# A change to a kernel

A Trainium2 kernel in raw Bass. Each change is traced through the code before it is run; then its result is given, and at the end why.

## The inputs

From the reference program:

~~~python
kernel_name = 'mk_gnn_preln_d4_gnn_r8_d888a6'
~~~

The reference program's inputs, by name, type and shape:

~~~text
x: float32 [6250, 256]
src: int32 [106250]
dst: int32 [106250]
edge_attr_64: float32 [106250, 64]
edge_weight: float32 [106250]
L0_gnn_fw1: float32 [256, 64]
L0_gnn_fb1: float32 [256]
L0_gnn_fw2: float32 [256, 256]
L0_gnn_fb2: float32 [256]
L0_gnn_w1: float32 [256, 256]
L0_gnn_w2: float32 [256, 256]
L0_gnn_b2: float32 [256]
L0_gnn_w3: float32 [256, 256]
L0_gnn_b3: float32 [256]
L1_gnn_W0: float32 [256, 256]
L1_gnn_att_src0: float32 [1, 8, 32]
L1_gnn_att_dst0: float32 [1, 8, 32]
L1_gnn_b0: float32 [256]
L1_gnn_W1: float32 [64, 256]
L1_gnn_att_src1: float32 [1, 1, 64]
L1_gnn_att_dst1: float32 [1, 1, 64]
L1_gnn_b1: float32 [64]
L2_gnn_W: float32 [256, 256]
L2_gnn_b: float32 [256]
L3_gnn_W1: float32 [256, 64]
L3_gnn_b1: float32 [64]
L3_gnn_g1: float32 [64]
L3_gnn_be1: float32 [64]
L3_gnn_W2: float32 [64, 2]
L3_gnn_b2: float32 [2]
L3_gnn_g2: float32 [2]
L3_gnn_be2: float32 [2]
L3_gnn_Wd: float32 [2, 256]
L3_gnn_bd: float32 [256]
~~~

## The kernel

This version passes the check below. Parts that the changes do not touch are left out, as marked.

~~~python
from contextlib import ExitStack, contextmanager
import concourse.bass as bass
from concourse import mybir
F32 = mybir.dt.float32
I32 = mybir.dt.int32
U32 = mybir.dt.uint32
U8 = mybir.dt.uint8
ALU = mybir.AluOpType
ACT = mybir.ActivationFunctionType
AX = mybir.AxisListType
P = 128
N = 6250
E = 106250
D = 256
KH = D // P
PLANES = KH + 1
# ... lines 17 to 21 left out
GT = 4
GROUPS = TILES // GT
NB = 4
ITERS = GROUPS // NB
CT = 4
CN = CT * P
# ... lines 28 to 30 left out
PEEL = 5
PAD_DST = 6300
NW = NP
HEADS = 8
# ... lines 35 to 45 left out
SEG = GT * NB
# ... lines 47 to 75 left out
class Chain:
    def __init__(self, eng, sem, base=0):
        self.eng, self.sem, self.base, self.n = eng, sem, base, 0
    def link(self, instruction):
        instruction.then_inc(self.sem, 1)
        self.n += 1
        self.eng.wait_ge(self.sem, self.base + self.n)
# ... lines 83 to 85 left out
class Phase:
# ... lines 87 to 97 left out
    def ps(self, name, cols, rows=P):
        return self.stack.enter_context(self.nc.psum_tensor(f"{self.tag}_{name}", [rows, cols], F32))
# ... lines 100 to 117 left out
    def __init__(self, base, pairs=None):
# ... lines 119 to 121 left out
def staggered(eng, step, lag, count=CHUNKS, peel=CHUNKS):
# ... lines 123 to 133 left out
    def __init__(self, base, turns=None):
# ... lines 135 to 137 left out
def in_turns(eng, step, lag, count):
    def outside(s):
        step(lambda j: Turn(s - j) if 0 <= s - j < count else None)
    peel = count % TURN
    for s in range(peel):
        outside(s)
    with eng.Fori(0, count // TURN) as turns:
        for q in range(TURN):
            step(lambda j: Turn(peel + q - j, turns))
    for s in range(count, count + lag):
        outside(s)
class Norm:
    def __init__(self, ph, shared, ring=2):
        self.ph, self.nc, self.shared, self.ring = ph, ph.nc, shared, ring
# ... lines 152 to 210 left out
def psum_pair(ph, name):
    ps = ph.ps(name, 2 * CT * D)
    return [ps[:, p * CT * D:(p + 1) * CT * D] for p in range(2)]
def wait_stored(eng, ph, stored, c, each=16):
# ... lines 215 to 235 left out
def constants(nc, dram, sh):
    with Phase(nc, "const") as ph:
# ... lines 238 to 243 left out
        with nc.Block() as block:
            @block.sync
            def _(sp):
                sp.dma_start(sh["src_sb"][:, :], dram["src_cols"][:, :]).then_inc(loaded, 16)
                sp.dma_start(sh["dst_sb"][:, :], dram["dst_cols"][:, :]).then_inc(loaded, 16)
# ... lines 249 to 251 left out
            def _(pool):
                nc.gpsimd.iota(iota_i[:, :], [[1, P]], base=0, channel_multiplier=0)
                nc.gpsimd.iota(part_i[:, :], [[0, 1]], base=0, channel_multiplier=1).then_inc(made, 1)
# ... lines 255 to 266 left out
                nc.vector.tensor_copy(sh["part"][:, :], part_i[:, :])
# ... lines 268 to 274 left out
def embed0(nc, dram, sh, acc):
    with Phase(nc, "n0") as ph:
# ... lines 277 to 292 left out
        with nc.Block() as block:
# ... lines 294 to 320 left out
            def _(dve):
# ... lines 322 to 331 left out
                def step(at):
                    if at(0) and isinstance(at(0).n, int) and at(0).n == 3:
                        penalties()
                    if at(0):
# ... lines 336 to 338 left out
                        if isinstance(c.n, int) and 0 < c.n < PEEL:
                            part = NW // (PEEL - 1)
                            nc.vector.memset(acc[:, :, (c.n - 1) * part:c.n * part], 0.0).then_inc(cleared, 1)
# ... lines 342 to 367 left out
def gather_all(nc, pool, ph, sh, table, rows, idx, used, per, idx_done, gathered):
    def indices(it, q):
        nc.gpsimd.tensor_copy(idx[q][:, :], sh["src_sb"][:, bass.ds(it * SEG, SEG)]).then_inc(idx_done, 1)
# ... lines 371 to 390 left out
def select_group(nc, sel, sh, g):
    col = sh["rel"][:, bass.ds(g * GT, GT)]
# ... lines 393 to 397 left out
class WindowBases:
    def __init__(self, eng, sh, tag, lag):
        self.eng, self.sh, self.lag, self.body = eng, sh, lag, None
        self.regs = [eng.alloc_register(f"{tag}_base{t}") for t in range(NB * GT)]
# ... lines 402 to 409 left out
    def load(self, tile, n):
        self.eng.load(self.regs[:n], self.sh["dst_sb"][0:1, bass.ds(tile, n)])
        return [self.eng.snap(r, min_val=0, max_val=PAD_DST) for r in self.regs[:n]]
# ... lines 413 to 421 left out
def edges_schnet(nc, dram, sh, acc):
    with Phase(nc, "l0") as ph:
# ... lines 424 to 441 left out
        psa = ph.ps("psa", 1024)
        S = ph.sem
# ... lines 444 to 457 left out
        added = S("added", GT)
        ph.begin()
        with nc.Block() as block:
            @block.sync
            def _(sp):
# ... lines 463 to 474 left out
                for w in range(2):
                    sp.dma_start(dram["pen_h"].rearrange("(t h) w e -> t h w e", h=HEADS)[:, :, w, :],
                                 dram["pen"][w, :, :].unsqueeze(1).to_broadcast([TILES, HEADS, P])).then_inc(pen_out, 16)
# ... lines 478 to 509 left out
            def _(dve):
                bases_of = WindowBases(dve, sh, "l0", 3)
# ... lines 512 to 535 left out
                def bias(it, b, h):
# ... lines 537 to 540 left out
                    nc.vector.tensor_tensor(msg[b % 2][:, 2 * h:2 * h + 2, :],
                                            psw[:, h * 512:(h + 1) * 512].rearrange("p (t n) -> p t n", n=D),
                                            fb2[:, :].unsqueeze(1).to_broadcast([P, 2, D]), ALU.add).then_inc(biased, 1)
# ... lines 544 to 550 left out
                def add(it, b, bases, t):
                    g = it * NB + b
                    if t % 2 == 0:
                        dve.wait_ge(win_done, 2 * g + t // 2 + 2 * NB + 1)
                    dve.wait_ge(added, GT * g + t + GT)
                    a = acc[:, :, bass.ds(bases[t], P)]
                    nc.vector.tensor_tensor(a, a, psa[:, t * D:(t + 1) * D].rearrange("p (k r) -> p k r", k=KH),
                                            ALU.add).then_inc(added, 1)
# ... lines 559 to 564 left out
                def step(it, b, first):
                    m, a = (None if first and b < k else back(it, b, k) for k in (2, 3))
                    bases = bases_of.step(it, b, first)
# ... lines 568 to 587 left out
                def tail(it):
                    for b in (NB - 2, NB - 1):
# ... lines 590 to 593 left out
                        bases = bases_of.group(it * NB + b - 1)
                        for t in range(GT):
                            add(it, b - 1, bases, t)
                    bases = bases_of.group(it * NB + NB - 1)
# ... lines 598 to 601 left out
            def _(pe):
# ... lines 603 to 628 left out
                def windows(it, b):
                    g = it * NB + b
                    pe.wait_ge(sel_done, g + 1)
                    for h in range(2):
                        pe.wait_ge(msg_done, 2 * g + h + 2 * NB + 1)
                        pe.wait_ge(added, GT * g + 2 * h + 2)
# ... lines 635 to 654 left out
def nodes_schnet(nc, dram, sh, acc):
    with Phase(nc, "n1") as ph:
# ... lines 657 to 667 left out
        S = ph.sem
# ... lines 669 to 682 left out
        with nc.Block() as block:
# ... lines 684 to 722 left out
            def _(act):
                act.preload_act_table_set(EXP_LN)
                def step(at):
                    if at(3):
# ... lines 727 to 729 left out
                        att_ps = nm.psT[c.p][:, 0:CT * 2 * HEADS].rearrange("p (t n) -> p t n", n=2 * HEADS)
                        nc.scalar.activation(O[c.p][:, :, D:D + HEADS], att_ps[:, :, 0:HEADS], ACT.Copy)
                        wait_stored(act, ph, a_stored, c)
                        nc.scalar.activation(A[c.p][:, :, :], att_ps, ACT.Copy).then_inc(a_done, 1)
# ... lines 734 to 751 left out
            def _(dve):
# ... lines 753 to 761 left out
                def softplus(c):
# ... lines 763 to 766 left out
                    for k in range(KH):
                        part = ssp[c.p][:, k, :]
# ... lines 769 to 771 left out
                def residual(c):
# ... lines 773 to 779 left out
                    nc.vector.tensor_tensor(nm.X[c.p][:, :, :], nm.X[c.p][:, :, :],
                                            b3[:, :].unsqueeze(1).to_broadcast([P, CT, D]), ALU.add).then_inc(x_done, 1)
                    dve.wait_ge(x_done, c.n + 1)
                    nm.statistics(dve, c)
                def table(c):
                    dve.wait_ge(mm_done, c.n + 3)
                    wait_stored(dve, ph, o_stored, c)
                    for k in range(2):
                        last = nc.vector.tensor_tensor(O[c.p][:, 2 * k:2 * k + 2, 0:D],
                                                       psO[c.p][:, k * 512:(k + 1) * 512].rearrange("p (t n) -> p t n", n=D),
                                                       gat_b[:, :].unsqueeze(1).to_broadcast([P, 2, D]), ALU.add)
# ... lines 791 to 802 left out
            def _(pe):
# ... lines 804 to 815 left out
                def hidden(c):
                    pe.wait_ge(y_added, c.n + 1)
                    for k in range(KH):
                        for f in range(KH):
                            last = nc.tensor.matmul(psO[c.p][:, k * CN:(k + 1) * CN], w2[:, f, k * P:(k + 1) * P],
                                                    acc[:, f, bass.ds(c.n * CN, CN)],
# ... lines 822 to 845 left out
                    if at(2):
                        tables(at(2), at(0))
                staggered(pe, step, 2)
def edges_gat(nc, dram, sh, acc):
    W2 = 2 * HEADS
# ... lines 851 to 856 stand in the diff
        pass_on, pass_back = ph.sb("pass_on", [HEADS, 2, TILES]), ph.sb("pass_back", [HEADS, TILES])
        rows = [ph.sb(f"rows{i}", [P, SEG, DW]) for i in range(RING)]
        sel = [ph.sb(f"sel{i}", [P, SEG, P]) for i in range(2)]
        wx = [ph.sb(f"wx{i}", [P, SEG * WC + P - WC]) for i in range(2)]
        win = [ph.sb(f"win{i}", [P, GT, W2]) for i in range(2 * NB)]
# ... lines 862 to 865 left out
        scan, full, both = ph.sb("scan", [P, 2, P]), ph.sb("full", [P, 2, P]), ph.sb("both", [P, P])
        tile_of, head_of = ph.sb("tile_of", [P, SEG]), ph.sb("head_of", [P, HEADS])
        head_t = ph.sb("head_t", [HEADS, P])
        minus0 = ph.sb("minus0", [P, 1])
        ends = ph.sb("ends", [P, 2, SEG])
        chain = ph.sb("chain", [HEADS, 2, SEG + 2])
        lanes, into = ph.sb("lanes", [P, 2, SEG]), ph.sb("into", [P, 2])
        logit = ph.sb("logit", [P, 2, SH])
        lrelu = [ph.sb(f"lrelu{i}", [P, 2, SH]) for i in range(2)]
        diff = [ph.sb(f"diff{i}", [P, SH]) for i in range(2)]
        att = [ph.sb(f"att{i}", [P, SH]) for i in range(2)]
# ... lines 877 to 886 stand in the diff
        acc_zero = S("acc_zero")
        loaded, setup, link_p = S("loaded"), S("setup"), S("link_p")
        gathered = [S(f"gathered{i}") for i in range(RING * NB)]
        win_in = [S(f"win_in{i}") for i in range(2 * NB)]
        pen_in = [S(f"pen_in{i}") for i in range(2)]
# ... lines 892 to 896 left out
        val_done = S("val_done", 2)
        scan_done, ends_done, ends_ps = S("scan_done"), S("ends_done"), S("ends_ps")
        first_done, carry_done, carry_ps = S("first_done"), S("carry_done", 1), S("carry_ps", 1)
        lane_done, into_done, full_done, both_done = S("lane_done", 1), S("into_done"), S("full_done"), S("both_done", 2)
        max_ps = S("max_ps", 1)
        sums_done, lrelu_done, logits = S("sums_done"), S("lrelu_done"), S("logits", 2)
        w_done = S("w_done")
        fall_ps, drop_done, alpha_done, scaled = S("fall_ps", 1), S("drop_done"), S("alpha_done"), S("scaled")
# ... lines 905 to 911 stand in the diff
               "prev": spare[0][:, 0:TILES].bitcast(I32), "next": spare[0][:, TILES:2 * TILES].bitcast(I32)}
        by_edge = lambda w: w[:, 0:SEG * WC].rearrange("p (t n) -> p t n", n=WC)
        ph.begin()
        with nc.Block() as block:
            @block.sync
            def _(sp):
# ... lines 918 to 921 left out
                regs = [sp.alloc_register(f"l1_row{t}") for t in range(GT)]
                def windows_of(c, b):
                    g = c.n * NB + b
                    hold(sp, ph, exp_in, g + 1)
                    for t, base in enumerate(window_bases(sp, regs, sh, g)):
                        sp.dma_start(win[c.p * NB + b][:, t, :], dram["att_tab"][bass.ds(base, P), :]
                                     ).then_inc(win_in[c.p * NB + b], 16)
                def step(at):
                    c = at(0)
                    hold(sp, ph, sel_t_done, (c.n + 1) * NB)
                    sp.dma_start(rel_b[c.p][:, :], dram["rel_row"][:, bass.ds(c.n * (NB * RUN), NB * RUN)].broadcast_to([P, NB * RUN])
                                 ).then_inc(rel_in[c.p], 16)
                    hold(sp, ph, both_done, c.n + 1)
                    sp.dma_start(pen[c.p][:, :, :], dram["pen_h"][bass.ds(c.n * SH, SH), :, :]).then_inc(pen_in[c.p], 16)
                    for b in range(NB):
                        windows_of(c, b)
                staggered(sp, step, 0, ITERS, 2)
            @block.gpsimd
            def _(pool):
                for n in range(ITERS):
                    r = n % RING
                    for b in range(NB):
                        pool.wait_ge(win_done, (n * NB + b + 1) * GT)
                        for t in range(GT):
                            j = b * GT + t
                            nc.gpsimd.indirect_dma_start(
                                out=rows[r][:, j, :], out_offset=None, in_=dram["tab1"][:, :],
                                in_offset=bass.IndirectOffsetOnAxis(ap=sh["src_sb"][:, n * SEG + j:n * SEG + j + 1].bitcast(U32),
# ... lines 950 to 952 left out
            def _(act):
                act.preload_act_table_set(EXP_LN)
                act.wait_ge(setup, 4)
                for k in range(PLANES):
                    last = nc.scalar.activation(acc[:, k, :], sh["iota"][:, 0:1].to_broadcast([P, NW]), ACT.Copy)
                last.then_inc(acc_zero, 1)
                def offset_t(c, b):
                    g = c.n * NB + b
                    if b == 0:
                        act.wait_ge(rel_in[c.p], c.k * 16 + 16)
                    act.wait_ge(exp_in, g + 3 + NB)
                    nc.scalar.activation(sel_t[b % 2][:, :], rel_b[c.p][:, b * RUN:(b + 1) * RUN], ACT.Abs,
                                         bias=minus[:, 0:1]).then_inc(off_t_done, 1)
                def select_t(c, b):
                    act.wait_ge(off_t_done, c.n * NB + b + 1)
                    nc.scalar.activation(sel_t[b % 2][:, :], sel_t[b % 2][:, :], ACT.Relu, scale=-1.0,
                                         bias=1.0).then_inc(sel_t_done, 1)
                def offset(c, b):
                    g = c.n * NB + b
                    act.wait_ge(win_done, (g + 1) * GT + (RING - 2) * NB * GT)
                    for t in range(GT):
                        last = nc.scalar.activation(sel[c.p][:, b * GT + t, :], sh["iota"][:, :], ACT.Abs, scale=-1.0,
                                                    bias=sh["rel"][:, bass.ds(g * GT + t, 1)])
                    last.then_inc(off_done, 1)
                def select(c, b):
                    act.wait_ge(off_done, c.n * NB + b + 1)
                    s = sel[c.p][:, b * GT:(b + 1) * GT, :].rearrange("p t e -> p (t e)")
                    nc.scalar.activation(s, s, ACT.Relu, scale=-1.0, bias=1.0).then_inc(sel_done, 1)
                def copy_att(c):
                    act.wait_ge(exp_in, c.n * NB + 3 * NB)
                    act.wait_ge(logits, c.n + 1)
                    nc.scalar.activation(att[c.p][:, :], att_ps, ACT.Copy).then_inc(att_done, 1)
                def weights(c):
                    act.wait_ge(logits, c.n + 3)
                    nc.scalar.activation(by_edge(wx[c.p])[:, :, 0:HEADS], diff[c.p][:, :].rearrange("p (t h) -> p t h", h=HEADS),
                                         ACT.Exp)
                    nc.scalar.activation(w_ps, diff[c.p][:, :], ACT.Exp).then_inc(w_done, 1)
                def shrink(c):
                    act.wait_ge(fall_ps, c.n + 2)
                    nc.scalar.activation(drop[:, :], psm[0:HEADS, fall_at:fall_at + 1], ACT.Relu,
                                         scale=-1.0).then_inc(drop_done, 1)
                    act.wait_ge(drop_done, c.n + 1)
                    if not (isinstance(c.n, int) and c.n == 0):
                        act.wait_ge(scaled, c.n)
                    act.wait_ge(alpha_ps, c.n + 1)
                    nc.scalar.activation(alpha[:, :], drop[:, :], ACT.Exp, scale=-1.0).then_inc(alpha_done, 1)
                def copy_src(c):
                    for b in range(NB):
                        act.wait_ge(gathered[c.r * NB + b], c.kr * 64 + 64)
                    act.wait_ge(logits, c.n + 1)
# ... lines 1003 to 1028 stand in the diff
                nc.vector.tensor_reduce(head_of[:, :], sh["ident"][:, :].rearrange("p (t h) -> p h t", h=HEADS), AX.X, ALU.add)
                nc.vector.tensor_copy(head_t[:, :].rearrange("h (t k) -> h t k", k=HEADS),
                                      sh["ident"][0:HEADS, 0:HEADS].unsqueeze(1).to_broadcast([HEADS, SEG, HEADS]))
                for k in range(KH):
                    per = HEADS // KH
                    nc.vector.tensor_copy(feat_t[:, k, :].rearrange("h (j n) -> h j n", n=HID),
                                          sh["ident"][0:HEADS, k * per:(k + 1) * per].unsqueeze(2).to_broadcast([HEADS, per, HID]))
                nc.vector.memset(chain[:, :, :], -BIG)
                nc.vector.memset(lrelu[1][:, :, :], 0.0)
                nc.vector.tensor_scalar(minus[:, :], sh["part"][:, :], -1.0, None, ALU.mult)
# ... lines 1039 to 1053 left out
                back = lambda a: a.rearrange("h (n t) -> h n t", t=SEG)
                nc.vector.tensor_tensor(back(pass_back[:, :])[:, :, ::-1], back(pass_on[:, 1, :]), back(one[:, :]),
                                        ALU.min).then_inc(setup, 1)
                nc.vector.tensor_tensor(is_last[:, :], sh["dst_sb"][:, :], next_c[:, :], ALU.not_equal).then_inc(setup, 1)
                dve.wait_ge(setup, 4)
                def tile_maxima(c):
                    dve.wait_ge(val_done, c.n + 3)
                    dve.wait_ge(pen_in[c.p], c.k * 16 + 16)
                    dve.wait_ge(both_done, c.n + 2)
                    nc.vector.tensor_tensor_scan(scan[:, 0, :], pen[c.p][:, 0, :], val_ps, -BIG, ALU.add, ALU.max)
                    nc.vector.tensor_tensor_scan(scan[:, 1, ::-1], pen[c.p][:, 1, ::-1], val_ps[:, ::-1],
# ... lines 1065 to 1067 left out
                    nc.vector.tensor_tensor(ends[:, :, :], tile_of[:, :].unsqueeze(1).to_broadcast([P, 2, SEG]),
                                            at_ends.unsqueeze(2).to_broadcast([P, 2, SEG]), ALU.mult).then_inc(ends_done, 1)
                def carries(c):
                    dve.wait_ge(ends_ps, c.n + 1)
                    dve.wait_ge(carry_ps, c.n + 1)
                    dve.wait_ge(carry_done, c.n + 1)
                    nc.vector.tensor_copy(chain[:, 0, 0:1], chain[:, 0, SEG:SEG + 1]).then_inc(first_done, 1)
                    dve.wait_ge(first_done, c.n + 1)
                    nc.vector.tensor_tensor_scan(chain[:, 0, 1:SEG + 1], pass_on[:, 0, bass.ds(c.n * SEG, SEG)],
                                                 psm[0:HEADS, ends_at:ends_at + SEG], chain[:, 0, 0:1], ALU.add, ALU.max)
                    nc.vector.tensor_tensor_scan(chain[:, 1, 0:SEG - 1][:, ::-1],
                                                 pass_back[:, bass.ds(c.n * SEG, SEG - 1)],
                                                 psm[0:HEADS, ends_at + SEG + 1:ends_at + 2 * SEG][:, ::-1],
                                                 -BIG, ALU.add, ALU.max).then_inc(carry_done, 1)
                def maxima(c):
                    dve.wait_ge(carry_ps, c.n + 2)
                    nc.vector.tensor_tensor(lanes[:, :, :], tile_of[:, :].unsqueeze(1).to_broadcast([P, 2, SEG]),
                                            psm[:, lanes_at:lanes_at + 2 * SEG].rearrange("p (w t) -> p w t", t=SEG),
# ... lines 1086 to 1089 left out
                    nc.vector.tensor_tensor_scan(full[:, 0, :], pen[c.p][:, 0, :], val_ps, into[:, 0:1], ALU.add, ALU.max)
                    nc.vector.tensor_tensor_scan(full[:, 1, ::-1], pen[c.p][:, 1, ::-1], val_ps[:, ::-1],
# ... lines 1092 to 1095 left out
                def logits_of(c):
# ... lines 1097 to 1100 left out
                    nc.vector.tensor_tensor(logit[:, 1, :], val_ps, att[c.p][:, :], ALU.add).then_inc(sums_done, 1)
                    nc.vector.tensor_tensor(by_edge(wx[c.p])[:, :, HEADS:W2], by_tile(val_ps),
                                            is_last[:, bass.ds(c.n * SEG, SEG)].unsqueeze(2).to_broadcast([P, SEG, HEADS]),
# ... lines 1104 to 1108 left out
                    dve.wait_ge(lrelu_done, c.n + 1)
                    nc.vector.tensor_tensor(diff[c.p][:, :], lrelu[c.p][:, 0, :], lrelu[c.p][:, 1, :],
                                            ALU.subtract).then_inc(logits, 1)
                def message(c, b):
                    part = slice(b * GT, (b + 1) * GT)
                    m = rows[c.r][:, part, 0:D].rearrange("p t (h n) -> p t h n", n=HID)
# ... lines 1115 to 1168 stand in the diff
                pe.wait_ge(setup, 1)
                def values(c):
                    pe.wait_ge(src_done, c.n + 1)
                    pe.wait_ge(logits, c.n + 2)
                    nc.tensor.transpose(val_ps, src_v[c.p][:, :], sh["ident"][:, :]).then_inc(val_done, 1)
                def tile_ends(c):
                    pe.wait_ge(ends_done, c.n + 1)
                    if not (isinstance(c.n, int) and c.n == 0):
                        pe.wait_ge(scaled, c.n)
                    pe.wait_ge(carry_done, c.n + 1)
                    nc.tensor.matmul(psm[0:HEADS, ends_at:ends_at + 2 * SEG], head_of[:, :],
                                     ends[:, :, :].rearrange("p w t -> p (w t)"), start=True, stop=True).then_inc(ends_ps, 1)
                def carry_lanes(c):
                    pe.wait_ge(carry_done, c.n + 2)
                    pe.wait_ge(lane_done, c.n + 1)
                    nc.tensor.matmul(psm[:, lanes_at:lanes_at + 2 * SEG].rearrange("p (w t) -> p w t", t=SEG), head_t[:, :],
                                     chain[:, :, 0:SEG], start=True, stop=True).then_inc(carry_ps, 1)
                def edge_maxima(c):
                    pe.wait_ge(both_done, c.n + 3)
                    nc.tensor.transpose(val_ps, both[:, :], sh["ident"][:, :]).then_inc(max_ps, 1)
                def falls(c):
                    pe.wait_ge(lrelu_done, c.n + 1)
                    if not (isinstance(c.n, int) and c.n == 0):
                        pe.wait_ge(drop_done, c.n)
                    out = psm[0:HEADS, fall_at:fall_at + 1]
                    nc.tensor.matmul(out, lrelu[1 - c.p][:, 1, (SEG - 1) * HEADS:SH], sh["ident"][:, P - 1:P],
                                     start=True, stop=False)
                    nc.tensor.matmul(out, lrelu[c.p][:, 1, 0:HEADS], minus0[:, :], start=False, stop=True).then_inc(fall_ps, 1)
                def spread(c):
                    pe.wait_ge(alpha_done, c.n + 1)
                    if not (isinstance(c.n, int) and c.n == 0):
                        pe.wait_ge(scaled, c.n)
                    for k in range(KH):
                        last = nc.tensor.matmul(psm[:, spread_at + k:spread_at + k + 1], feat_t[:, k, :], alpha[:, :],
                                                start=True, stop=True)
                    last.then_inc(alpha_ps, 1)
                def expand(c, b):
                    g = c.n * NB + b
                    pe.wait_ge(sel_t_done, g + 1 + 2 * NB)
                    pe.wait_ge(win_in[c.p * NB + b], c.k * 64 + 64)
                    if b == 0:
                        pe.wait_ge(att_done, c.n + 1)
                    for t in range(GT):
                        col = (b * GT + t) * HEADS
                        last = nc.tensor.matmul(att_ps[:, col:col + HEADS], sel_t[b % 2][:, t * P:(t + 1) * P],
                                                win[c.p * NB + b][:, t, HEADS:W2], start=True, stop=True)
                    last.then_inc(exp_in, 1)
                def windows(c, b):
                    g = c.n * NB + b
                    pe.wait_ge(sel_done, g + 1)
                    pe.wait_ge(msg_done, g + 1)
                    for t in range(GT):
# ... lines 1221 to 1254 stand in the diff
                    if m:
                        windows(m, 0)
                in_turns(pe, step, 2, ITERS)
def nodes_gat(nc, dram, sh, acc):
    W2 = 2 * HEADS
    DEEP = 3
    with Phase(nc, "n2") as ph:
# ... lines 1262 to 1270 left out
        ps = ph.ps("psU", DEEP * CT * D)
        psU = [ps[:, r * CT * D:(r + 1) * CT * D] for r in range(DEEP)]
        psd = ph.ps("psd", 1024)
        dd_of = lambda n: psd[:, n % 2 * 512:n % 2 * 512 + CT * W2].rearrange("p (t n) -> p t n", n=W2)
        S = ph.sem
# ... lines 1276 to 1292 left out
        with nc.Block() as block:
            @block.sync
            def _(sp):
                sp.dma_start(w[:, :, :], by_half(dram["mean_w"])).then_inc(w_in, 16)
                sp.dma_start(mean_b[:, :], on_all(dram["mean_b"], D)).then_inc(w_in, 16)
                sp.dma_start(dram["deg_row"][:, :], acc[W2:W2 + 1, KH, 0:NP]).then_inc(deg_out, 16)
# ... lines 1299 to 1458 left out
            def _(pe):
                pe.wait_ge(w_in, 32)
                def sums(n):
# ... lines 1462 to 1464 left out
                    for t in range(CT):
                        for k in range(KH):
                            col = t * D + k * P
# ... lines 1468 to 1493 left out
def edges_rows(nc, dram, sh, tag, table, width, acc, deep, degree):
# ... lines 1495 to 1504 left out
    with Phase(nc, tag) as ph:
# ... lines 1506 to 1510 left out
        deg_in, acc_zero, cols_done, cols_in = ph.sem("deg_in"), ph.sem("acc_zero"), ph.sem("cols_done"), ph.sem("cols_in")
        counted, ranked, rooted, spread, roots = (ph.sem(n) for n in ("counted", "ranked", "rooted", "spread", "roots"))
        psa = ph.ps("psa", deep * GT * wide)
        iota_ps = ph.ps("iota_ps", 512)[:, 0:P]
        S = ph.sem
# ... lines 1516 to 1522 left out
        added = S("added", deep * GT)
        by_tile = lambda g: psa[:, g % deep * GT * wide:(g % deep + 1) * GT * wide].rearrange("p (t n) -> p t n", n=wide)
        def fetch_rows(eng, h):
            regs = [eng.alloc_register(f"{tag}_row{h}{i}") for i in range(16)]
# ... lines 1527 to 1531 left out
            for i, g in enumerate(mine):
# ... lines 1533 to 1537 left out
                for j in range(0, P, 16):
                    eng.load(regs, src_r[0:1, h, i % 2, j:j + 16])
                    for k, reg in enumerate(regs):
                        row = eng.snap(reg, min_val=0, max_val=NP - 1)
                        eng.dma_start(own[h][i % 2][j + k:j + k + 1, :], table[bass.ds(row, 1), :]).then_inc(row_in[h][i % 2], 16)
        ph.begin()
        with nc.Block() as block:
# ... lines 1545 to 1551 left out
            def _(act):
                for k in range(KH):
                    last = nc.scalar.activation(acc[:, k, :], sh["iota"][:, 0:1].to_broadcast([P, NW]), ACT.Copy)
                last.then_inc(acc_zero, 1)
# ... lines 1556 to 1573 left out
            def _(dve):
                regs = [dve.alloc_register(f"{tag}_base{t}") for t in range(GT)]
                def select(g):
                    dve.wait_ge(win_done, g + 1)
                    col = sh["rel"][:, g * GT:(g + 1) * GT]
                    nc.vector.tensor_tensor(sel[g % ROWS][:, :, :], iota_ps.unsqueeze(1).to_broadcast([P, GT, P]),
                                            col.unsqueeze(2).to_broadcast([P, GT, P]), ALU.is_equal).then_inc(sel_done, 1)
                def add(g):
                    bases = window_bases(dve, regs, sh, g)
                    dve.wait_ge(win_done, g + ROWS + 1)
                    for t in range(GT):
                        dve.wait_ge(added, GT * (g + deep) + t)
                        if width == D:
                            a = acc[:, :, bass.ds(bases[t], P)]
                            p = by_tile(g)[:, t, :].rearrange("p (k r) -> p k r", k=KH)
                        else:
                            a = acc[:, bass.ds(bases[t], P)]
                            p = by_tile(g)[0:rows_n, t, :]
                        nc.vector.tensor_tensor(a, a, p, ALU.add).then_inc(added, 1)
                def degrees():
                    ch = Chain(dve, cols_done)
                    nc.vector.tensor_scalar(upto[:, :], sh["iota"][:, :], sh["part"][:, 0:1], None, ALU.is_ge).then_inc(cols_in, 1)
# ... lines 1596 to 1608 left out
                    dve.wait_ge(acc_zero, 1)
# ... lines 1610 to 1620 left out
            def _(pe):
# ... lines 1622 to 1624 left out
                nc.tensor.matmul(psa[:, NT:2 * NT], sh["ones"][:, :], deg_c[:, :], start=True, stop=True).then_inc(counted, 1)
# ... lines 1626 to 1636 left out
                for g in range(GROUPS):
# ... lines 1638 to 1643 left out
                    pe.wait_ge(added, GT * (g + 1))
# ... lines 1645 to 1650 left out
def edges_gcn(nc, dram, sh, acc, keep, one, cont, keep_long, long_row):
    DEEP, BUFS = 5, 3
# ... lines 1653 to 1655 left out
    SPANS = [-(-(-(-N // P) - j) // MIX) for j in range(MIX)]
# ... lines 1657 to 1666 left out
    with Phase(nc, "l3") as ph:
# ... lines 1668 to 1680 left out
        part = [ph.sb(f"part{i}", [P, SPANS[0], H3]) for i in range(2)]
        own = [[ph.sb(f"own{h}{q}", [P, H3]) for q in range(2)] for h in range(2)]
        src_r = ph.sb("src_r", [1, 2, 2, P], I32)
        psa = ph.ps("psa", DEEP * GT * P)
# ... lines 1685 to 1687 left out
        S = ph.sem
# ... lines 1689 to 1699 left out
        added = S("added", DEEP * GT)
        by_tile = lambda g: psa[:, g % DEEP * GT * P:(g % DEEP + 1) * GT * P].rearrange("p (t n) -> p t n", n=P)
        found_of = lambda n: found[:, n % 2 * 512:n % 2 * 512 + WIDE]
        def first_indices(eng, h):
            regs = [eng.alloc_register(f"l3_row{h}{i}") for i in range(16)]
# ... lines 1705 to 1709 left out
        def fetch_rows(eng, h, regs, i):
# ... lines 1711 to 1715 left out
            for j in range(0, P, 16):
                eng.load(regs, src_r[0:1, h, i % 2, j:j + 16])
                for k, reg in enumerate(regs):
                    row = eng.snap(reg, min_val=0, max_val=NP - 1)
                    eng.dma_start(own[h][i % 2][j + k:j + k + 1, :], table[bass.ds(row, 1), :]).then_inc(row_in[h][i % 2], 16)
        ph.begin()
        with nc.Block() as block_:
            @block_.sync
            def _(sp):
                sp.dma_start(runs[:, :], dram["src_runs"][:, :]).then_inc(runs_in, 16)
                regs = first_indices(sp, 0)
# ... lines 1727 to 1776 left out
            def _(act):
                act.dma_start(tabs[:, :, :], table.rearrange("(t p) n -> p t n", p=P)).then_inc(tabs_in, 16)
                regs = first_indices(act, 1)
# ... lines 1780 to 1792 left out
            def _(dve):
                regs = [dve.alloc_register(f"l3_base{t}") for t in range(GT)]
                def select(g):
                    dve.wait_ge(win_done, g + 1)
                    col = sh["rel"][:, g * GT:(g + 1) * GT]
                    nc.vector.tensor_tensor(sel[g % ROWS][:, :, :], iota_ps.unsqueeze(1).to_broadcast([P, GT, P]),
                                            col.unsqueeze(2).to_broadcast([P, GT, P]), ALU.is_equal).then_inc(sel_done, 1)
                def add(g):
                    bases = window_bases(dve, regs, sh, g)
                    dve.wait_ge(win_done, g + ROWS + 1)
                    for t in range(GT):
                        dve.wait_ge(added, GT * (g + DEEP) + t)
                        a = acc[:, bass.ds(bases[t], P)]
                        nc.vector.tensor_tensor(a, a, by_tile(g)[0:H3, t, :], ALU.add).then_inc(added, 1)
                def one_hots(n):
# ... lines 1808 to 1812 left out
                    nc.vector.tensor_tensor(hot[n % BUFS][:, :, :], row.unsqueeze(1).to_broadcast([P, MIX, P]),
                                            at_ps.unsqueeze(2).to_broadcast([P, MIX, P]), ALU.is_equal).then_inc(hot_done, 1)
# ... lines 1815 to 1881 left out
            def _(pe):
# ... lines 1883 to 1892 left out
                for g in range(GROUPS):
# ... lines 1894 to 1903 left out
                    pe.wait_ge(added, GT * (g + 1))
# ... lines 1905 to 1908 left out
def nodes_mean(nc, dram, sh, acc, acc3, inv, dinv_c):
    DEEP = 4
    with Phase(nc, "n3") as ph:
# ... lines 1912 to 1917 left out
        ps = ph.ps("psU", DEEP * CT * D)
        psU = [ps[:, r * CT * D:(r + 1) * CT * D] for r in range(DEEP)]
        S = ph.sem
# ... lines 1921 to 1934 left out
        with nc.Block() as block:
            @block.sync
            def _(sp):
                sp.dma_start(w[:, :, :], by_half(dram["gcn_w1"])).then_inc(w_in, 16)
                def load(n):
                    r = n % DEEP
                    after(sp, norm_done, n - DEEP + 1)
                    after(sp, x_stored[r], 16 * (n // DEEP))
                    sp.dma_start(X[r][:, :, :], node_rows(dram["x2"], n)).then_inc(x_in[r], 16)
# ... lines 1944 to 2038 left out
            def _(pe):
                pe.wait_ge(w_in, 16)
                def back(n):
                    after(pe, copied, n - DEEP + 1)
                    for t in range(CT):
                        for k in range(KH):
                            col = t * D + k * P
# ... lines 2046 to 2092 left out
def nodes_gcn(nc, dram, sh, dinv, acc3, acc4):
    with Phase(nc, "n4") as ph:
# ... lines 2095 to 2099 left out
        ps = ph.ps("ps", 1024)
        HC = CN // 2
        S = ph.sem
# ... lines 2103 to 2107 left out
        with nc.Block() as block:
# ... lines 2109 to 2124 left out
            def _(dve):
# ... lines 2126 to 2129 left out
                with dve.Fori(0, CHUNKS) as c:
                    for h in range(2):
                        dve.wait_ge(mm_done, c * 2 + h + 3)
                        col = bass.ds(c * CN + h * HC, HC)
# ... lines 2134 to 2144 left out
def edges_pairs(nc, dram, sh, acc4, last_edge, has, dinv_c, keep, one, cont, keep_long, long_row):
# ... lines 2146 to 2152 left out
    with Phase(nc, "l4") as ph:
# ... lines 2154 to 2181 left out
        S = ph.sem
# ... lines 2183 to 2188 left out
        ends_done, ends_ps, carry_done, carry_ps = S("ends_done"), S("ends_ps"), S("carry_done"), S("carry_ps")
# ... lines 2190 to 2197 left out
        with nc.Block() as block:
            @block.sync
            def _(sp):
                def load(it, q):
                    for buf, name in ((lo_b, "lo_row"), (hi_b, "hi_row")):
                        sp.dma_start(buf[q][:, :], dram[name][:, bass.ds(it * SP_N, SP_N)]
                                     .broadcast_to([P, SP_N])).then_inc(bytes_in[q], 16)
# ... lines 2205 to 2292 left out
            def _(dve):
                ch = Chain(dve, link)
                nc.vector.tensor_scalar(minus[:, :], sh["part"][:, :], -1.0, None, ALU.mult).then_inc(setup, 1)
# ... lines 2296 to 2308 left out
                    nc.vector.tensor_scalar(hot[b][:, :], lo_b[q][:, b * RUN:(b + 1) * RUN], sh["part"][:, 0:1], None,
                                            ALU.is_equal).then_inc(hot_dve, 1)
# ... lines 2311 to 2344 left out
                nc.vector.tensor_tensor(spread[:, :, :], at_run[:, :].unsqueeze(1).to_broadcast([P, QUADS, LANES]),
                                        scan[:, :, RUN - 1:RUN].to_broadcast([P, QUADS, LANES]), ALU.mult).then_inc(ends_done, 1)
                dve.wait_ge(ends_ps, 3)
                nc.vector.tensor_copy(col_t[:, :], psg[0:OC, RUN:RUN + P]).then_inc(carry_done, 1)
                ch.link(nc.vector.tensor_tensor_scan(total[:, :], one[:, :], psg[0:OC, 0:CHAIN], 0.0, ALU.mult, ALU.add))
                nc.vector.memset(carry[:, 0:1], 0.0)
                nc.vector.tensor_tensor(carry[:, 1:], cont[:, 1:], total[:, 0:CHAIN - 1], ALU.mult).then_inc(carry_done, 1)
# ... lines 2352 to 2372 left out
                ch.link(nc.vector.tensor_scalar(valid[:, full:full + 1, :], sh["part"][:, 0:1].unsqueeze(2).to_broadcast([P, 1, OC]),
                                                float(N % P), None, ALU.is_lt))
# ... lines 2375 to 2408 left out
            def _(pe):
# ... lines 2410 to 2437 left out
                pe.wait_ge(ends_done, 1)
# ... lines 2439 to 2443 left out
                pe.wait_ge(carry_done, 2)
# ... lines 2445 to 2485 left out
def bass_gnn_stack(nc, dram):
    with ExitStack() as ctx:
        def keep(name, shape, dtype=F32):
            return ctx.enter_context(nc.sbuf_tensor(name, shape, dtype))
        sh = {"ident": keep("ident", [P, P]), "iota": keep("iota", [P, P]), "ones": keep("ones", [P, P]),
              "eps": keep("eps", [P, 1]), "part": keep("part", [P, 1]), "pair": keep("pair", [P, 1]), "src_sb": keep("src_sb", [P, TILES], I32),
              "dst_sb": keep("dst_sb", [P, TILES], I32), "rel": keep("rel", [P, TILES])}
        constants(nc, dram, sh)
        with nc.sbuf_tensor("acc0", [P, KH, NW], F32) as acc:
# ... lines 2495 to 2497 left out
        with nc.sbuf_tensor("acc1", [P, PLANES, NW], F32) as acc:
            edges_gat(nc, dram, sh, acc)
            nodes_gat(nc, dram, sh, acc)
        with ExitStack() as last:
# ... lines 2502 to 2509 left out
            with nc.sbuf_tensor("dinv_r", [H3, NW], F32) as dinv_r, nc.sbuf_tensor("acc3", [H3, NW], F32) as acc3:
                with nc.sbuf_tensor("acc2", [P, KH, NW], F32) as acc:
# ... lines 2512 to 2560 left out
~~~

## The check

Each version is built for the chip and then run in the instruction-level simulator with its race detector on. The run must end, and the outputs must be finite and agree with the reference within bounds. A version can fail by a data race, a semaphore race, a deadlock, NaN or inf, wrong values, a read of memory that it has not written, or a refusal by the build. The simulator fills memory that was never written with NaN and refuses most reads of bytes that still belong to an earlier tile.

## Change 1, to the kernel above

~~~diff
--- before.py
+++ after.py
@@ -851,6 +851,8 @@
     WC = W2 + 1
     DW = D + HEADS
     SH = SEG * HEADS
+    DEEP = 6
+    EARLY = 2
     with Phase(nc, "l1") as ph:
         next_c = ph.sb("next_c", [P, TILES], I32)
         is_last = ph.sb("is_last", [P, TILES])
@@ -877,10 +879,11 @@
         src_v = [ph.sb(f"src_v{i}", [P, SH]) for i in range(2)]
         drop, alpha = ph.sb("drop", [HEADS, 1]), ph.sb("alpha", [HEADS, 1])
         feat_t = ph.sb("feat_t", [HEADS, KH, P])
-        att_ps = ph.ps("att_ps", 512)[:, 0:SH]
-        psm = ph.ps("psm", 512)
-        val_ps, w_ps = ph.ps("val_ps", 512)[:, 0:SH], ph.ps("w_ps", 512)[:, 0:SH]
-        psa = ph.ps("psa", GT * 512)
+        steps_ps = ph.ps("steps_ps", 512)
+        psm, val_ps, att_ps = (steps_ps[:, i * SH:(i + 1) * SH] for i in range(3))
+        w_ps = ph.ps("w_ps", 512)[:, 0:SH]
+        psa = ph.ps("psa", DEEP * 512)
+        bank_of = lambda c, b, t: (c.r * SEG + b * GT + t) % DEEP * 512
         ends_at, lanes_at, fall_at = 0, 2 * SEG, 4 * SEG
         spread_at = fall_at + 1
         S = ph.sem
@@ -905,7 +908,7 @@
         alpha_ps, src_done = S("alpha_ps", 1), S("src_done")
         msg_done = S("msg_done")
         win_done = S("win_done", RING * NB * GT)
-        added = S("added", GT)
+        added = S("added", DEEP)
         spare = [s[0:HEADS, :, :].rearrange("h t e -> h (t e)") for s in sel]
         one = spare[1][:, 0:TILES]
         row = {"first": ph.sb("row_first", [HEADS, TILES], I32), "last": spare[1][:, TILES:2 * TILES].bitcast(I32),
@@ -1003,26 +1006,30 @@
                     nc.scalar.activation(src_v[c.p][:, :].rearrange("p (t h) -> p t h", h=HEADS), rows[c.r][:, :, D:DW],
                                          ACT.Copy).then_inc(src_done, 1)
                 def step(at):
-                    c, m = at(0), at(1)
+                    n, c, m = at(0), at(1), at(2)
                     if m:
+                        copy_att(m)
                         copy_src(m)
-                        copy_att(m)
                     for b in range(NB):
-                        if c:
+                        if c and b >= EARLY:
                             offset_t(c, b)
                         if m:
                             offset(m, b)
-                        if c:
+                        if c and b >= EARLY:
                             select_t(c, b)
                         if m:
                             select(m, b)
+                    if n:
+                        for b in range(EARLY):
+                            offset_t(n, b)
+                            select_t(n, b)
                     if m:
                         weights(m)
                         shrink(m)
-                in_turns(act, step, 1, ITERS)
+                in_turns(act, step, 2, ITERS)
             @block.vector
             def _(dve):
-                regs = [dve.alloc_register(f"l1_base{t}") for t in range(SEG)]
+                regs = [[dve.alloc_register(f"l1_base{p}_{t}") for t in range(SEG)] for p in range(2)]
                 ch = Chain(dve, link_p)
                 eye = sh["ident"][:, :].rearrange("p (t h) -> p t h", h=HEADS)
                 nc.vector.tensor_reduce(tile_of[:, :], eye, AX.X, ALU.add)
@@ -1115,54 +1122,60 @@
                     w = w_ps.rearrange("p (t h) -> p t h", h=HEADS)[:, part, :]
                     nc.vector.tensor_tensor(m, m, w.unsqueeze(3).to_broadcast([P, GT, HEADS, HID]),
                                             ALU.mult).then_inc(msg_done, 1)
-                def bases_of(c):
-                    dve.load(regs, sh["dst_sb"][0:1, bass.ds(c.n * SEG, SEG)])
-                    return [dve.snap(r, min_val=0, max_val=PAD_DST) for r in regs]
-                def add(c, b, all_bases, rescale=False):
+                def load_bases(c):
+                    dve.load(regs[c.p], sh["dst_sb"][0:1, bass.ds(c.n * SEG, SEG)])
+                def base_of(c, j):
+                    return dve.snap(regs[c.p][j], min_val=0, max_val=PAD_DST)
+                def rescale(c):
+                    if isinstance(c.n, int) and c.n == 0:
+                        dve.wait_ge(acc_zero, 1)
+                    base = base_of(c, 0)
+                    dve.wait_ge(alpha_ps, c.n + 2)
+                    dve.wait_ge(added, c.n * SEG + DEEP)
+                    a = acc[:, 0:KH, bass.ds(base, 1)]
+                    nc.vector.tensor_tensor(a, a, psm[:, spread_at:spread_at + KH].unsqueeze(2), ALU.mult)
+                    a = acc[0:HEADS, KH, bass.ds(base, 1)]
+                    nc.vector.tensor_tensor(a, a, alpha[:, :], ALU.mult).then_inc(scaled, 1)
+                def add(c, b):
                     g = c.n * NB + b
-                    bases = all_bases[b * GT:(b + 1) * GT]
-                    if rescale and isinstance(c.n, int) and c.n == 0:
-                        dve.wait_ge(acc_zero, 1)
-                    if rescale:
-                        dve.wait_ge(alpha_ps, c.n + 2)
-                        dve.wait_ge(added, GT * (g + 1))
-                        a = acc[:, 0:KH, bass.ds(bases[0], 1)]
-                        nc.vector.tensor_tensor(a, a, psm[:, spread_at:spread_at + KH].unsqueeze(2), ALU.mult)
-                        a = acc[0:HEADS, KH, bass.ds(bases[0], 1)]
-                        nc.vector.tensor_tensor(a, a, alpha[:, :], ALU.mult).then_inc(scaled, 1)
+                    bases = [base_of(c, b * GT + t) for t in range(GT)]
+                    if b == 0:
                         dve.wait_ge(scaled, c.n + 1)
                     for t in range(GT):
                         dve.wait_ge(win_done, (g + RING * NB) * GT + t + 1)
-                        dve.wait_ge(added, (g + 1) * GT + t)
+                        dve.wait_ge(added, g * GT + t + DEEP)
                         a = acc[:, :, bass.ds(bases[t], P)]
-                        part = psa[:, t * 512:t * 512 + PLANES * P].rearrange("p (k c) -> p k c", c=P)
+                        at = bank_of(c, b, t)
+                        part = psa[:, at:at + PLANES * P].rearrange("p (k c) -> p k c", c=P)
                         nc.vector.tensor_tensor(a, a, part, ALU.add).then_inc(added, 1)
                 def step(at):
                     c, m, a = at(0), at(1), at(2)
+                    if a:
+                        rescale(a)
                     if m:
                         tile_maxima(m)
                     if a:
                         message(a, 1)
-                        bases = bases_of(a)
-                        add(a, 0, bases, True)
+                        add(a, 0)
                     if m:
                         carries(m)
                     if a:
                         message(a, 2)
-                        add(a, 1, bases)
+                        add(a, 1)
                     if m:
                         maxima(m)
                     if a:
                         message(a, 3)
                     if m:
+                        load_bases(m)
                         logits_of(m)
                     if a:
-                        add(a, 2, bases)
+                        add(a, 2)
                     if m:
                         dve.wait_ge(w_done, m.n + 1)
                         message(m, 0)
                     if a:
-                        add(a, 3, bases)
+                        add(a, 3)
                 in_turns(dve, step, 2, ITERS)
             @block.tensor
             def _(pe):
@@ -1221,34 +1234,36 @@
                         j = b * GT + t
                         pe.wait_ge(added, g * GT + t + 1)
                         for k in range(PLANES):
-                            col = t * 512 + k * P
+                            col = bank_of(c, b, t) + k * P
                             left = rows[c.r][:, j, k * P:(k + 1) * P] if k < KH else wx[c.p][:, j * WC:j * WC + P]
                             last = nc.tensor.matmul(psa[:, col:col + P], left, sel[c.p][:, j, :], start=True, stop=True)
                         last.then_inc(win_done, 1)
                 def step(at):
                     c, m, a = at(0), at(1), at(2)
+                    if m:
+                        pe.wait_ge(ends_done, m.n + 1)
                     if c:
                         expand(c, 0)
+                        expand(c, 1)
                     if m:
                         tile_ends(m)
                     if a:
                         windows(a, 1)
+                    if m:
+                        pe.wait_ge(carry_done, m.n + 2)
                     if c:
-                        expand(c, 1)
+                        expand(c, 2)
+                        expand(c, 3)
                     if m:
                         carry_lanes(m)
                     if a:
                         windows(a, 2)
-                    if c:
-                        expand(c, 2)
                     if m:
                         edge_maxima(m)
-                        falls(m)
                     if a:
                         windows(a, 3)
-                    if c:
-                        expand(c, 3)
                     if m:
+                        falls(m)
                         spread(m)
                     if c:
                         values(c)
~~~

### Trace

1. Hunks in order:
   - DEEP=6 and EARLY=2 are added.
   - PSUM: psm, val_ps and att_ps become 128-column slices of one bank, `steps_ps`. w_ps keeps a bank, and psa grows from 4 to 6 banks with a rotating `bank_of`.
   - `added` gets base 6.
   - ACT: the lag becomes 2, copy_att goes ahead of copy_src, and offset_t/select_t for b<2 run a step earlier.
   - DVE: there are two register sets, rescale is split off and moved ahead of tile_maxima, and load_bases runs before logits_of.
   - PE: waits on ends_done and carry_done are added, expands are paired, and falls moves after windows(a,3).

2. Space. One bank for `steps_ps`, one for w_ps and six for psa make 8 banks, the whole PSUM. SH = 16*8 = 128, so psm uses columns 0..127 of `steps_ps`: ends 0..31, lanes 32..63, fall 64, spread 65..66. val_ps is 128..255 and att_ps is 256..383. Nothing overlaps in bytes.

3. psa rotation. Does `bank_of` match the semaphores? The bank is (r*16 + j) % 6 with c.r = n % RING. RING is left out. If 16*RING is no multiple of 6, the ring wrap puts two tiles less than 6 apart in one bank. With RING=3, 48 % 6 = 0, and consecutive tiles rotate cleanly. `rows` has RING buffers and `offset` uses (RING-2)*16 as slack, which fits 3, though the value is not printed. PE for tile j waits `added >= g*4+t+1`; with base 6 that means tile index-6 was added. The first six tiles pass at once. Tile 6 waits for 7, the add of tile 0. DVE's wait g*4+t+6 means every earlier add is complete. These counts agree.

4. Registers. `load_bases(m)` fills regs[m.p], while add(a,2) and add(a,3) still use regs[a.p]; m = a+1 gives the other parity. rescale(a) in the next step reads the set loaded for it. The first load is for n=0 in step 1 and its first use is in step 2. This closes.

5. Deadlock. PE step s has c=s, m=s-1, a=s-2. PE waits for ends_done(m) before expand(c,0). DVE reaches tile_maxima(m) after rescale(a), which needs spread(a) from PE step s-1, and after values(m), also from step s-1. ACT's copy_att(m), needed by expand(c,0) if att_done has base 1, opens ACT step s+1 and needs only expand(m,3). offset_t(c,2) needs expand(c,0), which sel_t from ACT step s feeds. The wait on carry_done(m) is fed by tile_ends(m), which is issued earlier on PE, and by add(a,0), whose windows(a,0) ended PE step s-1. No cycle appears.

6. The shared bank, PE writes against DVE reads inside a step.
   - expand(c,0) and expand(c,1) come after ends_done(m), so rescale(a) and the tile_maxima scans have finished. tile_ends(m) follows on PE, and DVE's next read, in carries, waits for ends_ps.
   - expand(c,2) and expand(c,3) wait for carry_done(m), so the carries read is over. maxima waits for carry_ps.
   - edge_maxima waits for both_done(m), after maxima.
   - falls waits for lrelu_done(m), after the val_ps reads that are printed in logits_of.

   These close. The added waits are exactly bank ordering for the merged slices.

7. The shared bank, ACT reads. shrink(m) reads psm fall after fall_ps. The next PE write, spread(m), waits for `alpha_done, c.n + 1`, which ACT posts after the drop read. That closes. The next ACT instruction is `copy_att(c)`, at the head of the following ACT step, and it reads att_ps in the same bank. Its waits are `exp_in, c.n * NB + 3 * NB` and `logits, c.n + 1`. From the sel_t reuse, offset_t(g) waits for exp_in g+7, the expand of g-2, so exp_in has base 8. copy_att(c) therefore waits for expand(c,3), which PE issued before carry_lanes(m), falls(m) and spread(m). logits has base 2, so c+1 means logits(c-2), a step ago. Both are met when shrink(m) ends.

8. Numbers, with m=4 and c=5. PE has done expand(5,3) and falls(4) and sits at spread(4), waiting for alpha_done 5. ACT posts drop_done 5, runs the Exp and posts alpha_done 5. PE then writes steps_ps columns 65 and 66 on all 128 partitions. ACT goes straight to copy_att(5): exp_in 32 is met (8 + 24) and logits 6 is long met, so it reads columns 256..383 on 128 partitions. Is there a line that puts one after the other? spread waits only for alpha_done and scaled, neither of which follows copy_att(5). copy_att waits only for exp_in and logits, neither of which follows spread(4). None exists. One signal lets both engines into the same bank and quadrants together. Before the change att_ps and psm were separate banks, so this pair was harmless.

9. By the Trainium skill's PSUM page, a TensorE write and a ScalarE read of one bank and quadrant must be semaphore-guarded by bank, and disjoint columns still collide. The hardware neither stalls nor arbitrates.

10. Second pair: rescale(a) on DVE reads columns 65..66 after alpha_ps, that is, right after spread(a). PE goes on to values(m), a transpose into val_ps in the same bank, which waits for src_done m+1 and logits m+2. logits m+2 means logits(a), which DVE finished before rescale(a); src_done comes from ACT. Neither follows rescale(a). tile_ends waits for `scaled`, but it comes later than values. This pair is unordered too. rescale(a) against copy_att(m) is also a DVE read beside an ACT read of one bank, with no order.

11. Accumulation bits. falls uses start=True and then start=False back to back on PE, with no other matmul between them. Other writes in the bank use start=True and are not accumulated onto, so clearing the bank's bits loses nothing. Values would stay right apart from the collision.

12. Forecast: counts, bases and registers hold. Merging three buffers into one bank leaves spread against copy_att, and values against rescale, with no ordering semaphore. The first pair is released by the same event, so overlap is expected in the first pipelined trips. A PSUM bank conflict, reported as a data race, is the expected first failure.

Verdict before the run: it fails with a data race (chance of passing: 11 in 100).

### Result

The version failed with a data race.

~~~text
PsumBankConflict: PSUM bank conflict (core 0): PE WRITE(l1_steps_ps) and the earlier Activation READ(l1_steps_ps) both use PSUM bank 0, partitions 0-31, and nothing orders them: the earlier instruction is Activation instruction #1494 and engine PE is only synchronized with Activation instructions through #1493.
Prior Instruction I-7456 : ACT Activation wait:S[l1_logits]>=2 out=[dt.float32@l1_att1_set:[[128, 128], [1, 128]]] in=[dt.float32@l1_steps_ps_set+256:[[512, 128], [1, 128]], 0, 1, 0] func=ActivationFunctionType.Copy  update:S[l1_att_done]++1
Current Instruction I-11663 :  PE Matmult wait:S[l1_alpha_done]>=1 out=[dt.float32@l1_steps_ps_set+65:[[512, 128], [1, 1]]] in=[dt.float32@l1_alpha_set:[[1, 8], [1, 1]], dt.float32@l1_feat_t_set:[[256, 8], [1, 128]]] start_tensor_calc=True stop_tensor_calc=True tile_size=(32, 128) tile_position=(0, 0) 
~~~

## Trying a fix

Steps 7 and 8 found this fault. The message's pair is `spread(0)`, the PE write at column 65 under `alpha_done` 1, and `copy_att(1)`, the Activation read at column 256 under `logits` 2. Step 10's `rescale` pairs need closing too. `copy_att(c)` should wait for `rescale(c-1)`, which itself follows `spread(c-1)`.

~~~diff
--- before.py
+++ after.py
@@ -983,4 +983,6 @@
                     nc.scalar.activation(s, s, ACT.Relu, scale=-1.0, bias=1.0).then_inc(sel_done, 1)
                 def copy_att(c):
+                    if not (isinstance(c.n, int) and c.n == 0):
+                        act.wait_ge(scaled, c.n)
                     act.wait_ge(exp_in, c.n * NB + 3 * NB)
                     act.wait_ge(logits, c.n + 1)
~~~

`scaled` at c puts `copy_att(c)` after `rescale(c-1)`, hence after `spread(c-1)`. `values(c)` waits for `src_done`, which follows `copy_att(c)` on ACT, so it also follows that rescale. No cycle appears: `rescale(c-1)` needs `alpha_done` and `w_done` of c-1, both posted before `copy_att(c)`, and nothing that `copy_att(c)` feeds. The last trip has no `copy_att` to await. What remains is a bank conflict or a count in left-out lines. Chance of passing: 83 in 100.

The patched version passed the check.

The pass confirms that one wait on `scaled` in `copy_att` removes the reported conflict; it cures the fault. It does not test the two `rescale` pairs alone, and the patched version was not run on a chip. What it gives up is overlap: `copy_att(c)`, and through `src_done` also `values(c)`, now wait for the adds of c-2. The same wait in `shrink(c)` is left redundant.

## Why change 1 failed

The rule that decides the case is on the Trainium skill's PSUM page: two engines on one bank and quadrant must be ordered, even at disjoint columns. Before the change `att_ps` and `psm` had banks of their own, and that alone kept these lines apart. That page says an overlap on trn2 raises an error and corrupts reads, so a run on a chip could end with that error and wrong values (not run).

The trace in hindsight. The forecast was right, and steps 7 and 8 decided it; step 8's sums (32 = 8 + 24, columns 65 and 66, `logits` 6) recount correctly.

Step 10's pairs, `rescale` against `values` and against `copy_att`, follow from the printed waits, but the failing run stopped before showing them. The patched version orders both through `scaled`.

The `exp_in` base in step 7 and the `att_done` base in step 5 were inferred from printed waits, since their own lines are left out, and RING=3 in step 3 was assumed. The results do not settle RING. Step 5 says that `copy_att(m)` needs only `expand(m,3)`, but its printed line also waits for `logits, c.n + 1`, which step 7 counts. The patched version adds only a wait and ran to its end, which bears out step 5's finding of no cycle.

To carry over. When PSUM buffers with separate banks are merged into one, list every pair of accesses by different engines that share a quadrant of the merged bank, reads against reads included, and find the wait or chain of waits that orders each, even where the columns are disjoint.
